# A change to a kernel

A Trainium2 kernel in raw Bass. Each change is traced through the code before it is run; then its result is given, and at the end why.

## The inputs

From the reference program:

~~~python
kernel_name = 'mk_seq_postln_d1_jaxref_r8_2de4f1'
_drawn_inputs = setup_inputs
def setup_inputs(seed: int=0):
    np.random.seed(seed)
    _w = jnp.asarray
    def _L0_attn_setup():
        import jax, jax.numpy as jnp
        import numpy as np
        B, S, D = (8, 512, 128)
        H, DK, DV, L = (8, 64, 64, 32)
        key = jax.random.key(seed)
        ks = jax.random.split(key, 6)
        x = jax.random.normal(ks[0], (B, S, D), dtype=jnp.float32)
        sd = 1.0 / np.sqrt(D)
        Wq = jax.random.normal(ks[1], (D, H * DK), dtype=jnp.float32) * sd
        Wk = jax.random.normal(ks[2], (D, H * DK), dtype=jnp.float32) * sd
        Wv = jax.random.normal(ks[3], (D, H * DV), dtype=jnp.float32) * sd
        betas = jax.random.normal(ks[4], (1, H, 1, DV), dtype=jnp.float32)
        Wo = jax.random.normal(ks[5], (H * DV, D), dtype=jnp.float32) * (1.0 / np.sqrt(H * DV))
        return {'x': x, 'Wq': Wq, 'Wk': Wk, 'Wv': Wv, 'betas': betas, 'Wo': Wo}
    _L0_attn_in = _L0_attn_setup()
    def _L0_ffn_setup():
        import jax, jax.numpy as jnp
        import numpy as np
        B, S, H, F, E = (4, 256, 128, 512, 8)
        key = jax.random.key(seed)
        ks = jax.random.split(key, 8)
        s = 1.0 / np.sqrt(H)
        sf = 1.0 / np.sqrt(F)
        return {'x': jax.random.normal(ks[0], (B, S, H), jnp.float32), 'wr': jax.random.uniform(ks[1], (H, E), jnp.float32, -s, s), 'br': jax.random.uniform(ks[2], (E,), jnp.float32, -s, s), 'w1': jax.random.uniform(ks[3], (E, H, F), jnp.float32, -s, s), 'b1': jax.random.uniform(ks[4], (E, F), jnp.float32, -s, s), 'w2': jax.random.uniform(ks[5], (E, F, H), jnp.float32, -sf, sf), 'b2': jax.random.uniform(ks[6], (E, H), jnp.float32, -sf, sf)}
    _L0_ffn_in = _L0_ffn_setup()
    _d = {'L0_attn_x': _L0_attn_in['x'], 'L0_attn_Wq': _L0_attn_in['Wq'], 'L0_attn_Wk': _L0_attn_in['Wk'], 'L0_attn_Wv': _L0_attn_in['Wv'], 'L0_attn_betas': _L0_attn_in['betas'], 'L0_attn_Wo': _L0_attn_in['Wo'], 'L0_ffn_wr': _L0_ffn_in['wr'], 'L0_ffn_br': _L0_ffn_in['br'], 'L0_ffn_w1': _L0_ffn_in['w1'], 'L0_ffn_b1': _L0_ffn_in['b1'], 'L0_ffn_w2': _L0_ffn_in['w2'], 'L0_ffn_b2': _L0_ffn_in['b2']}
    _x0 = _d['L0_attn_x']
    _d['L0_attn_x'] = jax.random.normal(jax.random.fold_in(jax.random.key(seed), 1), (1, 2048, 128), dtype=_x0.dtype)
    del _x0
    return _d
def setup_inputs(seed=0):
    import zlib
    import numpy as np
    out = dict(_drawn_inputs(seed))
    spreads = {}
    factors = {'L0_ffn_b1': 3.144}
    for name, (base, spread) in spreads.items():
        noise = np.random.default_rng([zlib.crc32(name.encode()), seed]).standard_normal(out[name].shape)
        drawn = base * np.exp(spread * noise) if base else spread * noise
        out[name] = jnp.asarray(drawn.astype(out[name].dtype))
    for name, factor in factors.items():
        out[name] = (out[name] * factor).astype(out[name].dtype)
    return out
~~~

## The kernel

This version passes the check below. Parts that the changes do not touch are left out, as marked.

~~~python
from contextlib import ExitStack
import concourse.bass as bass
from concourse import mybir
ALU = mybir.AluOpType
ACT = mybir.ActivationFunctionType
AX_X = mybir.AxisListType.X
F32 = mybir.dt.float32
I32 = mybir.dt.int32
U32 = mybir.dt.uint32
P = 128
EPS = 1e-5
def build_program(nc, x, wq, wk, wv, betas, wo, wr, br, w1, b1, w2, b2, out):
    _, S, D = x.shape
    H, DV = betas.shape[1], betas.shape[3]
    DK = wq.shape[1] // H
    L = 32
    E, _, F = w1.shape
    NT = S // P
    NP = H // 2
    HD = H * DV
    FC = F // P
    PL = P - L
    V1 = DV + 1
    NS = (S + E * (P - 1)) // P
    ROW = D + 1
    REGION = S
    DUMMY = E * REGION
    SCALE = 1.0 / float(DK) ** 0.5
# ... lines 29 to 32 left out
    routed = nc.dram_tensor("routed_rows", [DUMMY + P, ROW], F32).ap()
    with ExitStack() as ctx:
        def sb(name, shape, dt=F32):
            return ctx.enter_context(nc.sbuf_tensor(name, shape, dt))
        def sem(name):
            return ctx.enter_context(nc.semaphore(name))
        x_sb = sb("x_sb", [P, NT * D])
        wq_sb, wk_sb, wv_sb = sb("wq_sb", [P, 512]), sb("wk_sb", [P, 512]), sb("wv_sb", [P, 512])
# ... lines 41 to 47 left out
        b1_rows = sb("b1_rows", [E * FC, P])
        gate, ungate = sb("gate", [P, HD]), sb("ungate", [P, HD])
        br_bc = sb("br_bc", [P, E])
        ident = sb("ident", [P, P])
        ones = sb("ones", [P, P])
        before = sb("before", [P, P])
        mask = sb("mask", [P, P])
        ids_i = sb("ids_i", [P, NT], I32)
        e_i = sb("e_i", [P, E], I32)
        e_f = sb("e_f", [P, E])
        base_f = sb("base_f", [P, E])
        fill = sb("fill", [P, NT, ROW], I32)
        xin = sb("xin", [P, 2, D])
        xT = sb("xT", [P, 2, P])
        qT, kT = sb("qT", [P, 2, NP, P]), sb("kT", [P, 2, NP, P])
        sqT, skT = sb("sqT", [P, 2, NP, P]), sb("skT", [P, 2, NP, P])
        q_exp, q_relu = sb("q_exp", [P, HD]), sb("q_relu", [P, HD])
        k_exp, k_relu = sb("k_exp", [P, HD]), sb("k_relu", [P, HD])
        sk = sb("sk", [P, 2, HD])
        v = sb("v", [P, 2, HD])
        vg, vu = sb("vg", [P, 2, H, V1]), sb("vu", [P, 2, H, DV])
        aT = sb("aT", [P, 2, H, P])
        mem = sb("mem", [P, 2, NP, 2 * V1])
        sl, pe_, pn = sb("sl", [P, 2, H, L]), sb("pexp", [P, 2, H, L]), sb("pnorm", [P, 2, H, L])
        pblk = sb("pblk", [P, 2, H, L])
        pT = sb("pT", [P, 2, H, P])
        smax, rowsum, rrow = sb("smax", [P, H]), sb("rowsum", [P, H]), sb("rrow", [P, H])
        den, pscale = sb("den", [P, H]), sb("pscale", [P, H])
# ... lines 76 to 109 left out
        bank = [ctx.enter_context(nc.psum_tensor(f"bank{i}", [P, 512], F32)) for i in range(8)]
        QB, KB, XB, AB, OB, TB = bank[0], bank[1], bank[2], bank[3:5], bank[5:7], bank[7]
        l_x0, l_x = sem("l_x0"), sem("l_x")
# ... lines 113 to 115 left out
        c_pool, c_id = sem("c_pool"), sem("c_id")
        c_dve, c_dve1 = sem("c_dve"), sem("c_dve1")
# ... lines 118 to 132 left out
        sent = [sem(f"sent{i}") for i in range(4)]
        def counted(eng, t, lo, hi):
            if isinstance(t, int):
                return lambda d: t + d + 1
            held = {d: eng.snap(t + (d + 1)) for d in range(lo, hi + 1)}
            return lambda d: held[d]
        def wait(eng, semaphore, value):
            if isinstance(value, int) and value <= 0:
                return
            eng.wait_ge(semaphore, value)
        def token_slots(eng, slot):
            for t in range(-1, 4):
                slot(t, t % 2, None)
            with eng.Fori(2, (NT - 2) // 2) as i:
                for u in range(2):
                    slot(eng.snap(i * 2 + u), u, i)
            for t in range(NT - 2, NT + 2):
                slot(t, t % 2, None)
        def tile_in(t, d):
            return not isinstance(t, int) or 0 <= t + d < NT
        def stored_value(t, u, i):
            if i is None:
                return 16 * ((t - 3) // 2 + 1)
            return i * 16 + (16 * u - 16)
        def in_moe(k):
            return 0 <= k < NS
        def turns(k):
            return 16 * (k // 4 + 1)
        def set_block(copy, b, u):
            r = slice(L * b, L * b + L)
            return copy(pT[r, u, :, L * b:L * b + L], pblk[r, u, :, :])
        block = ctx.enter_context(nc.Block())
        @block.sync
        def _(sp):
            xv = x.rearrange("a (t p) d -> p (a t) d", p=P)
            xd = x_sb[:, :].rearrange("p (t d) -> p t d", d=D)
            sp.dma_start(xd[:, 0:2], xv[:, 0:2]).then_inc(l_x0, 16)
            sp.dma_start(wq_sb[:, :], wq).then_inc(l_wqk, 16)
            sp.dma_start(wk_sb[:, :], wk).then_inc(l_wqk, 16)
            sp.dma_start(xd[:, 2:NT], xv[:, 2:NT]).then_inc(l_x, 16)
            sp.dma_start(w1_v[:, :, 0:F], w1.rearrange("e h f -> h e f")).then_inc(l_moe, 16)
            for e in range(E):
                sp.dma_start(w2_v[:, e, 0:FC * D].rearrange("p (c n) -> p c n", c=FC),
                             w2[e].rearrange("(c p) n -> p c n", p=P)).then_inc(l_moe, 16)
            sp.wait_ge(filler, 2)
            for e in range(E):
                sp.dma_start(routed[e * REGION:(e + 1) * REGION, :].rearrange("(p j) c -> p (j c)", p=P).bitcast(I32),
                             fill[:, :, :].rearrange("p j c -> p (j c)")).then_inc(filled, 16)
            sp.dma_start(routed[DUMMY:DUMMY + P, :].bitcast(I32), fill[:, 0, :]).then_inc(filled, 16)
            sp.wait_ge(stored[0], 16 * (NT // 2))
            sp.wait_ge(stored[1], 16 * (NT // 2))
            sp.wait_ge(sched, 13)
            for k in range(NS):
                row = sp.value_load(row_i[0:1, k:k + 1], min_val=0, max_val=DUMMY)
                wait(sp, got[k % 4], turns(k - 4))
                sp.dma_start(xg[:, k * ROW:(k + 1) * ROW], routed[bass.ds(row, P), :]).then_inc(got[k % 4], 16)
        @block.gpsimd
        def _(pool):
            nc.gpsimd.memset(ones[:, :], 1.0).then_inc(c_pool, 1)
            nc.gpsimd.memset(ident[:, :], 0.0).then_inc(c_pool, 1)
            pool.wait_ge(c_pool, 2)
            nc.gpsimd.affine_select(out=ident[:, :], in_=ident[:, :], compare_op=ALU.not_equal, fill=1.0, base=0,
                                    pattern=[[-1, P]], channel_multiplier=1).then_inc(c_id, 1)
            pool.wait_ge(l_x0, 16)
            nc.gpsimd.tensor_copy(xin[:, 0, :], x_sb[:, 0:D]).then_inc(s["xin_ready"], 1)
            nc.gpsimd.affine_select(out=before[:, :], in_=ones[:, :], compare_op=ALU.is_gt, fill=0.0, base=0,
                                    pattern=[[1, P]], channel_multiplier=-1).then_inc(c_id, 1)
            nc.gpsimd.iota(ids_i[:, :], [[P, NT]], base=0, channel_multiplier=1).then_inc(c_id, 1)
            nc.gpsimd.iota(e_i[:, :], [[1, E]], base=0, channel_multiplier=0).then_inc(c_id, 1)
            nc.gpsimd.iota(seq_i[:, 0:NT], [[P, NT]], base=0, channel_multiplier=0).then_inc(c_id, 1)
            nc.gpsimd.iota(seq_i[:, NT:NT + NS], [[1, NS]], base=0, channel_multiplier=0).then_inc(c_id, 1)
            nc.gpsimd.affine_select(out=upto[:, :, :], in_=ones[0:1, 0:E * E].rearrange("p (a b) -> p a b", a=E),
                                    compare_op=ALU.is_ge, fill=0.0, base=0, pattern=[[1, E], [-1, E]],
                                    channel_multiplier=0).then_inc(c_id, 1)
            nc.gpsimd.iota(fill[:, :, D:ROW], [[0, NT]], base=4096, channel_multiplier=0).then_inc(filler, 1)
            def slot(t, u, i):
                n = counted(pool, t, -3, 1)
                w = 1 - u
                if tile_in(t, 1) and not (isinstance(t, int) and t < 0):
                    if isinstance(t, int) and t == 1:
                        pool.wait_ge(l_x, 16)
                    wait(pool, s["xT_done"], n(-1))
                    nc.gpsimd.tensor_copy(xin[:, w, :], x_sb[:, bass.ds((t + 1) * D, D)]).then_inc(s["xin_ready"], 1)
                if tile_in(t, -1):
                    wait(pool, stored[w], stored_value(t, u, i))
                    nc.gpsimd.tensor_copy(x1[:, w, D:ROW].bitcast(I32), ids_i[:, bass.ds(t - 1, 1)])
                    pool.wait_ge(s["mv_ready"], n(-1))
                    nc.gpsimd.tensor_tensor(var[:, w, :], mv[:, w, 1:2], eps[:, :], ALU.add).then_inc(s["var_ready"], 1)
                    pool.wait_ge(s["var_ready"], n(-1))
                    nc.gpsimd.tensor_tensor(rstd[:, w, :], var[:, w, :], mhalf[:, :], ALU.pow) \
                        .then_inc(s["rstd_ready"], 1)
                if tile_in(t, -2):
                    pool.wait_ge(filled, 16 * (E + 1))
                    pool.wait_ge(s["slot_ready"], n(-2))
                    nc.gpsimd.indirect_dma_start(
                        out=routed, out_offset=bass.IndirectOffsetOnAxis(ap=place_i[:, u:u + 1], axis=0),
                        in_=x1[:, u, :], in_offset=None, bounds_check=DUMMY - 1, oob_is_err=False) \
                        .then_inc(stored[u], 16)
                    wait(pool, s["cum_ready"], n(-3))
                    nc.gpsimd.tensor_tensor(cum[:, :], cum[:, :], oh[:, u, :], ALU.add).then_inc(s["cum_ready"], 1)
                if tile_in(t, 1):
                    pool.wait_ge(s["v_ready"], n(1))
                    nc.gpsimd.tensor_tensor(vg[:, w, :, 0:DV], v[:, w, :].rearrange("p (h d) -> p h d", h=H),
                                            gate[:, :].rearrange("p (h d) -> p h d", h=H), ALU.mult) \
                        .then_inc(s["vg_ready"], 1)
            pool.wait_ge(c_id, 7)
            pool.wait_ge(c_dve, 3)
            pool.wait_ge(g_dve, 2)
            token_slots(pool, slot)
            for k in range(NS + 1):
                u = k % 2
                if in_moe(k):
                    pool.wait_ge(m["ymv_ready"], k + 1)
                    nc.gpsimd.tensor_tensor(var[:, u, :], mv[:, u, 1:2], eps[:, :], ALU.add).then_inc(m["yvar_ready"], 1)
                    pool.wait_ge(m["yvar_ready"], k + 1)
                    nc.gpsimd.tensor_tensor(rstd[:, u, :], var[:, u, :], mhalf[:, :], ALU.pow) \
                        .then_inc(m["yrstd_ready"], 1)
                if in_moe(k - 1):
                    pool.wait_ge(m["ob_ready"], k)
                    nc.gpsimd.indirect_dma_start(
                        out=out.rearrange("a s d -> (a s) d"),
# ... lines 254 to 256 left out
            for j in range(4):
                pool.wait_ge(sent[j], turns(NS - 1 - (NS - 1 - j) % 4))
        @block.scalar
        def _(act):
            act.dma_start(gate[:, :], betas.rearrange("a h b d -> (a b) (h d)").to_broadcast([P, HD])) \
                .then_inc(l_beta, 16)
            act.dma_start(wv_sb[:, :], wv).then_inc(l_wv, 16)
            act.dma_start(wo_sb[:, :, :], wo.rearrange("(c p) n -> p c n", p=P)).then_inc(l_late, 16)
            act.dma_start(wr_sb[:, :], wr).then_inc(l_late, 16)
            act.dma_start(br_bc[:, :], br.rearrange("(a e) -> a e", a=1).to_broadcast([P, E])).then_inc(l_late, 16)
            act.dma_start(b1_rows[:, :], b1.rearrange("e (c p) -> (e c) p", p=P)).then_inc(l_late, 16)
            act.dma_start(b2_sb[:, :], b2.rearrange("(a e) d -> a (e d)", a=1).to_broadcast([P, E * D])) \
# ... lines 269 to 271 left out
            def slot(t, u, i):
                n = counted(act, t, -1, 1)
                w = 1 - u
                if tile_in(t, 0):
                    for g in range(2):
                        act.wait_ge(s[f"s{g}_done"], n(0))
                        sv = (QB, KB)[g][:, :].rearrange("p (h j) -> p h j", h=4)
                        for b in range(4):
                            r = slice(L * b, L * b + L)
                            last = nc.scalar.activation(sl[r, u, g:H:2, :], sv[r, :, L * b:L * b + L],
                                                        ACT.Copy)
                    last.then_inc(s["sl_ready"], 1)
                if tile_in(t, -1):
                    act.wait_ge(s["attT_done"], n(-1))
                    nc.scalar.activation(attT[:, w, :, :].rearrange("p c n -> p (c n)"), TB[:, :], ACT.Copy) \
                        .then_inc(s["attT_ready"], 1)
                if tile_in(t, 0):
                    act.wait_ge(s["sub_ready"], n(0))
                    nc.scalar.activation(pe_[:, u, :, :], sl[:, u, :, :], ACT.Exp, scale=SCALE) \
                        .then_inc(s["exp_ready"], 1)
                    act.wait_ge(s["skt_done"], n(0))
                    nc.scalar.activation(sk[:, u, :], XB[:, :], ACT.Copy).then_inc(s["sk_tok_ready"], 1)
                if tile_in(t, 1):
                    act.wait_ge(s["xT_done"], n(1))
                    nc.scalar.activation(xT[:, w, :], XB[:, 0:P], ACT.Copy).then_inc(s["xT_ready"], 1)
                    act.wait_ge(s["v_done"], n(1))
                    nc.scalar.activation(v[:, w, :], XB[:, :], ACT.Copy).then_inc(s["v_ready"], 1)
                if tile_in(t, 0):
                    act.wait_ge(s["pblk_ready"], n(0))
                    for b in (2, 3):
                        last = set_block(lambda o, a: nc.scalar.activation(o, a, ACT.Copy), b, u)
                    last.then_inc(s["pT2_ready"], 1)
                if tile_in(t, 1):
                    for c, src, raw, ex, re in (("q", QB, qT, q_exp, q_relu), ("k", KB, kT, k_exp, k_relu)):
                        act.wait_ge(s[f"{c}_done"], n(1))
                        nc.scalar.activation(raw[:, w, :, :].rearrange("p c n -> p (c n)"), src[:, :], ACT.Copy)
                        nc.scalar.activation(ex[:, :], src[:, :], ACT.Exp)
                        nc.scalar.activation(re[:, :], src[:, :], ACT.Relu).then_inc(s[f"{c}_ready"], 1)
                if tile_in(t, -1):
                    act.wait_ge(s["x1T_done"], n(-1))
                    nc.scalar.activation(x1T[:, w, :], TB[:, 0:P], ACT.Copy).then_inc(s["x1T_ready"], 1)
            token_slots(act, slot)
            act.wait_ge(sched, 13)
            act.wait_ge(l_moe, 16 * (E + 2))
            act.wait_ge(b1_ready, 1)
            for k in range(-2, NS):
                u, w = k % 2, 1 - k % 2
                if in_moe(k + 1):
                    act.wait_ge(m["xgt_done"], k + 2)
                    nc.scalar.activation(xgT[:, w, :], (XB, TB)[w][:, 0:P], ACT.Copy).then_inc(m["xgT_ready"], 1)
                if in_moe(k):
                    act.wait_ge(m["h_done"], k + 1)
# ... lines 324 to 334 left out
        def _(pe):
            def half(h):
                return slice(DK * (h % 2), DK * (h % 2) + DK)
# ... lines 338 to 340 left out
            def slot(t, u, i):
# ... lines 342 to 367 left out
                    last.then_inc(s["attT_done"], 1)
                if tile_in(t, 0):
                    pe.wait_ge(s["sk_ready"], n(0))
                    wait(pe, s["mem_ready"], n(-1))
                    for h in range(H):
                        p, g = h // 2, h % 2
                        last = nc.tensor.matmul(AB[g][:, p * PL:(p + 1) * PL], skT[half(h), u, p, :],
                                                sqT[half(h), u, p, L:P], start=True, stop=True)
                        if p == NP - 1:
                            last.then_inc(s[f"a{g}_done"], 1)
                    pe.wait_ge(s["v_ready"], n(0))
                    for p in range(NP):
                        last = nc.tensor.transpose(XB[:, p * P:(p + 1) * P], skT[:, u, p, :], ident[:, :])
                    last.then_inc(s["skt_done"], 1)
# ... lines 382 to 389 left out
                if tile_in(t, -2):
                    pe.wait_ge(s["oh_ready"], n(-2))
                    pe.wait_ge(s["a_ready"], NT if isinstance(t, int) and t >= NT else n(0))
                    wait(pe, s["cum_ready"], n(-3))
                    nc.tensor.matmul(AB[0][:, 0:E], before[:, :], oh[:, u, :], start=True, stop=False)
                    nc.tensor.matmul(AB[0][:, 0:E], ones[:, :], cum[:, :], start=False, stop=True) \
                        .then_inc(s["rank_done"], 1)
                def next_x():
                    pe.wait_ge(s["xin_ready"], n(1))
                    wait(pe, s["sk_tok_ready"], n(0))
                    nc.tensor.transpose(XB[:, 0:P], xin[:, w, :], ident[:, :]).then_inc(s["xT_done"], 1)
                if tile_in(t, 0):
                    pe.wait_ge(s["a_ready"], n(0))
                    pe.wait_ge(s["vg_ready"], n(0))
                    wait(pe, s["mem_ready"], n(-1))
                    for g in range(2):
                        for q in range(2):
                            p = 2 * g + q
                            nc.tensor.matmul(OB[g][:, q * 2 * V1:(q + 1) * 2 * V1], sqT[:, u, p, :], mem[:, u, p, :],
                                             start=(q == 0), stop=False, skip_group_check=True)
                        for h in range(4 * g, 4 * g + 4):
                            last = nc.tensor.matmul(OB[g][:, (h % 4) * V1:(h % 4 + 1) * V1], aT[:, u, h, :],
                                                    vg[:, u, h, :], start=False, stop=True, skip_group_check=True)
                        if g == 0 and tile_in(t, 1):
                            next_x()
                    last.then_inc(s["o_done"], 1)
                elif tile_in(t, 1):
                    next_x()
                if tile_in(t, 1):
                    pe.wait_ge(s["xT_ready"], n(1))
                    nc.tensor.matmul(XB[:, :], xT[:, w, :], wv_sb[:, :], start=True, stop=True).then_inc(s["v_done"], 1)
                    wait(pe, s["sl_ready"], n(0))
                    for c, dst, wt in (("q", QB, wq_sb), ("k", KB, wk_sb)):
                        for p in range(NP):
                            last = nc.tensor.matmul(dst[:, p * P:(p + 1) * P], wt[:, p * P:(p + 1) * P], xT[:, w, :],
                                                    start=True, stop=True)
                        last.then_inc(s[f"{c}_done"], 1)
                if tile_in(t, -1):
                    pe.wait_ge(s["x1_ready"], n(-1))
                    nc.tensor.transpose(TB[:, 0:P], x1[:, w, 0:D], ident[:, :]).then_inc(s["x1T_done"], 1)
                if tile_in(t, 0):
                    pe.wait_ge(s["sk_tok_ready"], n(0))
# ... lines 432 to 438 left out
            token_slots(pe, slot)
            pe.wait_ge(s["cum_ready"], NT)
            nc.tensor.matmul(TB[0:1, 0:E], ones[:, 0:1], cum[:, :], start=True, stop=True).then_inc(n_done, 1)
            nc.tensor.transpose(KB[:, 0:E * FC], b1_rows[:, :], ident[0:E * FC, 0:E * FC]).then_inc(b1_T, 1)
            pe.wait_ge(sched, 13)
            for k in range(-2, NS):
# ... lines 445 to 466 left out
        def _(dve):
            V = nc.vector
            V.memset(mhalf[:, :], -0.5).then_inc(c_dve1, 1)
            V.memset(eps[:, :], EPS).then_inc(c_dve1, 1)
            V.memset(pT[:, :, :, :], 0.0).then_inc(c_dve1, 1)
            V.memset(mem[:, :, :, :], 0.0).then_inc(c_dve1, 1)
            V.memset(cum[:, :], 0.0).then_inc(c_dve1, 1)
            V.memset(vg[:, :, :, DV:V1], 1.0).then_inc(c_dve1, 1)
            V.memset(aT[:, :, :, 0:L], 0.0).then_inc(c_dve1, 1)
            for b in range(4):
                V.memset(mask[L * b:L * b + L, 0:L * (b + 1)], 0.0).then_inc(c_dve1, 1)
                if b < 3:
                    V.memset(mask[L * b:L * b + L, L * (b + 1):P], 1.0).then_inc(c_dve1, 1)
            dve.wait_ge(c_dve1, 14)
            V.memset(mem[0:DK, 0, :, DV:V1], 1.0 / DK).then_inc(c_dve, 1)
            V.memset(mem[DK:P, 0, :, V1 + DV:2 * V1], 1.0 / DK).then_inc(c_dve, 1)
            V.memset(fill[:, :, 0:D], 0).then_inc(filler, 1)
            dve.wait_ge(g_exp, 1)
            V.tensor_scalar(ungate[:, :], gate[:, :], 1.0, None, ALU.add).then_inc(g_dve, 1)
            dve.wait_ge(g_dve, 1)
            V.reciprocal(gate[:, :], ungate[:, :]).then_inc(g_dve, 1)
            dve.wait_ge(g_dve, 2)
            V.tensor_scalar(ungate[:, :], gate[:, :], -1.0, 1.0, ALU.mult, ALU.add).then_inc(g_dve, 1)
            dve.wait_ge(c_id, 7)
            V.tensor_scalar(e_f[:, :], e_i[:, :], float(-E), None, ALU.add)
            V.tensor_copy(steps[:, :], seq_i[:, 0:NT])
            V.tensor_copy(tile_n[:, :], seq_i[:, NT:NT + NS])
            V.tensor_scalar(base_f[:, :], e_i[:, :], float(REGION), None, ALU.mult).then_inc(c_dve, 1)
            dve.wait_ge(c_dve, 3)
            dve.wait_ge(g_dve, 3)
            dve.wait_ge(l_x0, 16)
            dve.wait_ge(l_x, 16)
            def bc(ap, *shape):
                return ap.unsqueeze(2).to_broadcast(list(shape))
            def keep_earlier(g, u):
                return V.tensor_tensor(aT[:, u, g:H:2, L:P], AB[g][:, 0:4 * PL].rearrange("p (h i) -> p h i", h=4),
                                       mask[:, L:P].unsqueeze(1).to_broadcast([P, 4, PL]), ALU.mult)
            def slot(t, u, i):
                n = counted(dve, t, -2, 1)
                w = 1 - u
                def link(ins, name, d):
                    ins.then_inc(s[name], 1)
                    dve.wait_ge(s[name], n(d))
# ... lines 510 to 517 left out
                if pp:
                    if isinstance(t, int) and t == 2:
                        dve.wait_ge(l_late, 64)
                    dve.wait_ge(s["rt_done"], n(-2))
                    V.tensor_tensor(score[:, :], TB[:, 256:256 + E], br_bc[:, :], ALU.add).then_inc(s["score_ready"], 1)
                if cur:
                    dve.wait_ge(s["sl_ready"], n(0))
                    V.tensor_reduce(smax[:, :], sl[:, u, :, :], AX_X, ALU.max).then_inc(s["max_ready"], 1)
                if pp:
                    dve.wait_ge(s["score_ready"], n(-2))
# ... lines 528 to 530 left out
                    V.tensor_tensor(sl[:, u, :, :], sl[:, u, :, :], bc(smax[:, :], P, H, L), ALU.subtract) \
                        .then_inc(s["sub_ready"], 1)
                if pp:
                    dve.wait_ge(s["top_ready"], n(-2))
                    V.scalar_tensor_tensor(out=cand[:, :], in0=score[:, :], scalar=top[:, 0:1], in1=e_f[:, :],
                                           op0=ALU.is_equal, op1=ALU.mult).then_inc(s["cand_ready"], 1)
                if cur:
                    dve.wait_ge(s["v_ready"], n(0))
                    V.tensor_tensor(vu[:, u, :, :].rearrange("p h d -> p (h d)"), v[:, u, :], ungate[:, :], ALU.mult) \
                        .then_inc(s["vu_ready"], 1)
                if pp:
                    dve.wait_ge(s["cand_ready"], n(-2))
                    V.tensor_reduce(first[:, :], cand[:, :], AX_X, ALU.min).then_inc(s["first_ready"], 1)
                if cur:
                    dve.wait_ge(s["a0_done"], n(0))
                    keep_earlier(0, u)
# ... lines 547 to 549 left out
                if cur:
                    dve.wait_ge(s["a1_done"], n(0))
                    keep_earlier(1, u).then_inc(s["a_ready"], 1)
                    dve.wait_ge(s["exp_ready"], n(0))
                    V.tensor_reduce(rowsum[:, :], pe_[:, u, :, :], AX_X, ALU.add).then_inc(s["sum_ready"], 1)
                if prv:
                    dve.wait_ge(s["wo_done"], n(-1))
# ... lines 557 to 564 left out
                if pp:
                    dve.wait_ge(s["rank_done"], n(-2))
                    if prv:
                        dve.wait_ge(s["stats_ready"], n(-1))
                    V.tensor_tensor(place[:, :], AB[0][:, 0:E], base_f[:, :], ALU.add).then_inc(s["place_ready"], 1)
                elif prv:
                    dve.wait_ge(s["stats_ready"], n(-1))
# ... lines 572 to 578 left out
                if prv:
                    dve.wait_ge(s["rstd_ready"], n(-1))
                    wait(dve, stored[w], stored_value(t, u, i))
                    V.tensor_scalar(x1[:, w, 0:D], resid[:, w, :], mv[:, w, 0:1], rstd[:, w, 0:1],
                                    ALU.subtract, ALU.mult).then_inc(s["x1_ready"], 1)
                if cur:
                    dve.wait_ge(s["o_done"], n(0))
                    for g in range(2):
                        o = OB[g][:, 0:4 * V1].rearrange("p (h d) -> p h d", h=4)[:, :, DV]
                        last = V.tensor_copy(den[:, 4 * g:4 * g + 4], o)
                    link(last, "den_ready", 0)
                    dve.wait_ge(s["rrow_ready"], n(0))
                    V.tensor_tensor(pscale[:, :], den[:, :], rrow[:, :], ALU.mult).then_inc(s["pscale_ready"], 1)
                    V.reciprocal(rden[:, u, :], den[:, :])
                    dve.wait_ge(s["pscale_ready"], n(0))
                    link(V.tensor_tensor(pn[:, u, :, :], pe_[:, u, :, :], bc(pscale[:, :], P, H, L), ALU.mult),
                         "pn_ready", 0)
                    link(V.transpose(pblk[:, u, :, :], pn[:, u, :, :]), "pblk_ready", 0)
                    set_block(V.tensor_copy, 0, u)
                    set_block(V.tensor_copy, 1, u).then_inc(s["pT_ready"], 1)
                if tile_in(t, 1):
                    for c, dst, ex, re in (("q", sqT, q_exp, q_relu), ("k", skT, k_exp, k_relu)):
                        dve.wait_ge(s[f"{c}_ready"], n(1))
                        last = V.scalar_tensor_tensor(out=dst[:, w, :, :].rearrange("p c n -> p (c n)"), in0=ex[:, :],
                                                      scalar=1.0, in1=re[:, :], op0=ALU.min, op1=ALU.add)
                    last.then_inc(s["sk_ready"], 1)
                if cur:
                    dve.wait_ge(s["u_done"], n(0))
                    for g in range(2):
                        for b in range(2):
                            r, c = slice(DK * b, DK * b + DK), slice(V1 * b, V1 * b + V1)
                            upd = AB[g][:, 0:4 * V1].rearrange("p (q n) -> p q n", q=2)
                            last = V.tensor_tensor(mem[r, w, 2 * g:2 * g + 2, c], upd[r, :, c],
                                                   mem[r, u, 2 * g:2 * g + 2, c], ALU.add)
                    last.then_inc(s["mem_ready"], 1)
            token_slots(dve, slot)
            did = [0]
            def step(ins):
                did[0] += 1
                ins.then_inc(sched, 1)
                dve.wait_ge(sched, did[0])
            def row3(ap, shape, axis):
                return ap.unsqueeze(axis).to_broadcast([1, *shape])
            dve.wait_ge(n_done, 1)
# ... lines 623 to 635 left out
            V.tensor_scalar(exp_i[:, :], passed[:, :], float(E - 1), None, ALU.min)
            V.tensor_scalar(row_i[:, :], row_a[:, :], float(DUMMY), None, ALU.min).then_inc(sched, 1)
            dve.wait_ge(sched, 13)
            dve.wait_ge(l_moe, 16 * (E + 2))
            dve.wait_ge(b1_T, 1)
            V.tensor_copy(w1_v[:, :, F:W1P], KB[:, 0:E * FC].rearrange("p (e c) -> p e c", c=FC)).then_inc(b1_ready, 1)
            for k in range(-1, NS + 1):
                u, w = k % 2, 1 - k % 2
# ... lines 644 to 664 left out
_INS = ['L0_attn_x', 'L0_attn_Wq', 'L0_attn_Wk', 'L0_attn_Wv', 'L0_attn_betas', 'L0_attn_Wo', 'L0_ffn_wr', 'L0_ffn_br',
        'L0_ffn_w1', 'L0_ffn_b1', 'L0_ffn_w2', 'L0_ffn_b2']
def kernel(**inputs):
# ... lines 668 to 673 left out
    for name in _INS:
        a = _np.ascontiguousarray(inputs[name])
        arrays[f"in_{name}"] = a
        args.append(nc.dram_tensor(f"in_{name}", a.shape, _mybir.dt.from_np(a.dtype), kind="ExternalInput").ap())
    shape = inputs['L0_attn_x'].shape
    args.append(nc.dram_tensor("out_0", shape, _mybir.dt.float32, kind="ExternalOutput").ap())
# ... lines 680 to 683 left out
~~~

## The check

Each version is built for the chip and then run in the instruction-level simulator with its race detector on. The run must end, and the outputs must be finite and agree with the reference within bounds. A version can fail by a data race, a semaphore race, a deadlock, NaN or inf, wrong values, a read of memory that it has not written, or a refusal by the build. The simulator fills memory that was never written with NaN and refuses most reads of bytes that still belong to an earlier tile.

## Change 1, to the kernel above

~~~diff
--- before.py
+++ after.py
@@ -51,14 +51,14 @@
         ident = sb("ident", [P, P])
         ones = sb("ones", [P, P])
         before = sb("before", [P, P])
-        mask = sb("mask", [P, P])
+        mask = sb("mask", [PL, PL])
         ids_i = sb("ids_i", [P, NT], I32)
         e_i = sb("e_i", [P, E], I32)
         e_f = sb("e_f", [P, E])
         base_f = sb("base_f", [P, E])
         fill = sb("fill", [P, NT, ROW], I32)
         xin = sb("xin", [P, 2, D])
-        xT = sb("xT", [P, 2, P])
+        xT = sb("xT", [P, 2, L + P])
         qT, kT = sb("qT", [P, 2, NP, P]), sb("kT", [P, 2, NP, P])
         sqT, skT = sb("sqT", [P, 2, NP, P]), sb("skT", [P, 2, NP, P])
         q_exp, q_relu = sb("q_exp", [P, HD]), sb("q_relu", [P, HD])
@@ -66,7 +66,7 @@
         sk = sb("sk", [P, 2, HD])
         v = sb("v", [P, 2, HD])
         vg, vu = sb("vg", [P, 2, H, V1]), sb("vu", [P, 2, H, DV])
-        aT = sb("aT", [P, 2, H, P])
+        aT = sb("aT", [PL, 2, H, PL])
         mem = sb("mem", [P, 2, NP, 2 * V1])
         sl, pe_, pn = sb("sl", [P, 2, H, L]), sb("pexp", [P, 2, H, L]), sb("pnorm", [P, 2, H, L])
         pblk = sb("pblk", [P, 2, H, L])
@@ -159,17 +159,20 @@
         def turns(k):
             return 16 * (k // 4 + 1)
         def set_block(copy, b, u):
-            r = slice(L * b, L * b + L)
-            return copy(pT[r, u, :, L * b:L * b + L], pblk[r, u, :, :])
+            q = (b + 3) % 4 * L
+            return copy(pT[L * b:L * b + L, u, :, q:q + L], pblk[q:q + L, u, :, :])
         block = ctx.enter_context(nc.Block())
         @block.sync
         def _(sp):
             xv = x.rearrange("a (t p) d -> p (a t) d", p=P)
             xd = x_sb[:, :].rearrange("p (t d) -> p t d", d=D)
-            sp.dma_start(xd[:, 0:2], xv[:, 0:2]).then_inc(l_x0, 16)
+            def load_x(lo, hi, semaphore):
+                sp.dma_start(xd[0:PL, lo:hi], xv[L:P, lo:hi]).then_inc(semaphore, 16)
+                sp.dma_start(xd[PL:P, lo:hi], xv[0:L, lo:hi]).then_inc(semaphore, 16)
+            load_x(0, 2, l_x0)
             sp.dma_start(wq_sb[:, :], wq).then_inc(l_wqk, 16)
             sp.dma_start(wk_sb[:, :], wk).then_inc(l_wqk, 16)
-            sp.dma_start(xd[:, 2:NT], xv[:, 2:NT]).then_inc(l_x, 16)
+            load_x(2, NT, l_x)
             sp.dma_start(w1_v[:, :, 0:F], w1.rearrange("e h f -> h e f")).then_inc(l_moe, 16)
             for e in range(E):
                 sp.dma_start(w2_v[:, e, 0:FC * D].rearrange("p (c n) -> p c n", c=FC),
@@ -193,11 +196,14 @@
             pool.wait_ge(c_pool, 2)
             nc.gpsimd.affine_select(out=ident[:, :], in_=ident[:, :], compare_op=ALU.not_equal, fill=1.0, base=0,
                                     pattern=[[-1, P]], channel_multiplier=1).then_inc(c_id, 1)
-            pool.wait_ge(l_x0, 16)
+            pool.wait_ge(l_x0, 32)
             nc.gpsimd.tensor_copy(xin[:, 0, :], x_sb[:, 0:D]).then_inc(s["xin_ready"], 1)
             nc.gpsimd.affine_select(out=before[:, :], in_=ones[:, :], compare_op=ALU.is_gt, fill=0.0, base=0,
                                     pattern=[[1, P]], channel_multiplier=-1).then_inc(c_id, 1)
-            nc.gpsimd.iota(ids_i[:, :], [[P, NT]], base=0, channel_multiplier=1).then_inc(c_id, 1)
+            nc.gpsimd.iota(ids_i[:, :], [[P, NT]], base=L, channel_multiplier=1).then_inc(c_id, 1)
+            pool.wait_ge(c_id, 3)
+            nc.gpsimd.iota(ids_i[PL:P, :], [[P, NT]], base=0, channel_multiplier=1).then_inc(c_id, 1)
+            pool.wait_ge(c_id, 4)
             nc.gpsimd.iota(e_i[:, :], [[1, E]], base=0, channel_multiplier=0).then_inc(c_id, 1)
             nc.gpsimd.iota(seq_i[:, 0:NT], [[P, NT]], base=0, channel_multiplier=0).then_inc(c_id, 1)
             nc.gpsimd.iota(seq_i[:, NT:NT + NS], [[1, NS]], base=0, channel_multiplier=0).then_inc(c_id, 1)
@@ -210,7 +216,7 @@
                 w = 1 - u
                 if tile_in(t, 1) and not (isinstance(t, int) and t < 0):
                     if isinstance(t, int) and t == 1:
-                        pool.wait_ge(l_x, 16)
+                        pool.wait_ge(l_x, 32)
                     wait(pool, s["xT_done"], n(-1))
                     nc.gpsimd.tensor_copy(xin[:, w, :], x_sb[:, bass.ds((t + 1) * D, D)]).then_inc(s["xin_ready"], 1)
                 if tile_in(t, -1):
@@ -235,7 +241,7 @@
                     nc.gpsimd.tensor_tensor(vg[:, w, :, 0:DV], v[:, w, :].rearrange("p (h d) -> p h d", h=H),
                                             gate[:, :].rearrange("p (h d) -> p h d", h=H), ALU.mult) \
                         .then_inc(s["vg_ready"], 1)
-            pool.wait_ge(c_id, 7)
+            pool.wait_ge(c_id, 8)
             pool.wait_ge(c_dve, 3)
             pool.wait_ge(g_dve, 2)
             token_slots(pool, slot)
@@ -278,8 +284,8 @@
                         sv = (QB, KB)[g][:, :].rearrange("p (h j) -> p h j", h=4)
                         for b in range(4):
                             r = slice(L * b, L * b + L)
-                            last = nc.scalar.activation(sl[r, u, g:H:2, :], sv[r, :, L * b:L * b + L],
-                                                        ACT.Copy)
+                            c = (b + 1) % 4 * L
+                            last = nc.scalar.activation(sl[r, u, g:H:2, :], sv[r, :, c:c + L], ACT.Copy)
                     last.then_inc(s["sl_ready"], 1)
                 if tile_in(t, -1):
                     act.wait_ge(s["attT_done"], n(-1))
@@ -293,7 +299,8 @@
                     nc.scalar.activation(sk[:, u, :], XB[:, :], ACT.Copy).then_inc(s["sk_tok_ready"], 1)
                 if tile_in(t, 1):
                     act.wait_ge(s["xT_done"], n(1))
-                    nc.scalar.activation(xT[:, w, :], XB[:, 0:P], ACT.Copy).then_inc(s["xT_ready"], 1)
+                    nc.scalar.activation(xT[:, w, L:L + P], XB[:, 0:P], ACT.Copy)
+                    nc.scalar.activation(xT[:, w, 0:L], XB[:, PL:P], ACT.Copy).then_inc(s["xT_ready"], 1)
                     act.wait_ge(s["v_done"], n(1))
                     nc.scalar.activation(v[:, w, :], XB[:, :], ACT.Copy).then_inc(s["v_ready"], 1)
                 if tile_in(t, 0):
@@ -371,8 +378,8 @@
                     wait(pe, s["mem_ready"], n(-1))
                     for h in range(H):
                         p, g = h // 2, h % 2
-                        last = nc.tensor.matmul(AB[g][:, p * PL:(p + 1) * PL], skT[half(h), u, p, :],
-                                                sqT[half(h), u, p, L:P], start=True, stop=True)
+                        last = nc.tensor.matmul(AB[g][0:PL, p * PL:(p + 1) * PL], skT[half(h), u, p, 0:PL],
+                                                sqT[half(h), u, p, 0:PL], start=True, stop=True)
                         if p == NP - 1:
                             last.then_inc(s[f"a{g}_done"], 1)
                     pe.wait_ge(s["v_ready"], n(0))
@@ -408,8 +415,8 @@
                             nc.tensor.matmul(OB[g][:, q * 2 * V1:(q + 1) * 2 * V1], sqT[:, u, p, :], mem[:, u, p, :],
                                              start=(q == 0), stop=False, skip_group_check=True)
                         for h in range(4 * g, 4 * g + 4):
-                            last = nc.tensor.matmul(OB[g][:, (h % 4) * V1:(h % 4 + 1) * V1], aT[:, u, h, :],
-                                                    vg[:, u, h, :], start=False, stop=True, skip_group_check=True)
+                            last = nc.tensor.matmul(OB[g][0:PL, (h % 4) * V1:(h % 4 + 1) * V1], aT[:, u, h, :],
+                                                    vg[0:PL, u, h, :], start=False, stop=True, skip_group_check=True)
                         if g == 0 and tile_in(t, 1):
                             next_x()
                     last.then_inc(s["o_done"], 1)
@@ -417,11 +424,11 @@
                     next_x()
                 if tile_in(t, 1):
                     pe.wait_ge(s["xT_ready"], n(1))
-                    nc.tensor.matmul(XB[:, :], xT[:, w, :], wv_sb[:, :], start=True, stop=True).then_inc(s["v_done"], 1)
+                    nc.tensor.matmul(XB[:, :], xT[:, w, 0:P], wv_sb[:, :], start=True, stop=True).then_inc(s["v_done"], 1)
                     wait(pe, s["sl_ready"], n(0))
-                    for c, dst, wt in (("q", QB, wq_sb), ("k", KB, wk_sb)):
+                    for c, dst, wt, o in (("q", QB, wq_sb, L), ("k", KB, wk_sb, 0)):
                         for p in range(NP):
-                            last = nc.tensor.matmul(dst[:, p * P:(p + 1) * P], wt[:, p * P:(p + 1) * P], xT[:, w, :],
+                            last = nc.tensor.matmul(dst[:, p * P:(p + 1) * P], wt[:, p * P:(p + 1) * P], xT[:, w, o:o + P],
                                                     start=True, stop=True)
                         last.then_inc(s[f"{c}_done"], 1)
                 if tile_in(t, -1):
@@ -472,12 +479,11 @@
             V.memset(mem[:, :, :, :], 0.0).then_inc(c_dve1, 1)
             V.memset(cum[:, :], 0.0).then_inc(c_dve1, 1)
             V.memset(vg[:, :, :, DV:V1], 1.0).then_inc(c_dve1, 1)
-            V.memset(aT[:, :, :, 0:L], 0.0).then_inc(c_dve1, 1)
-            for b in range(4):
-                V.memset(mask[L * b:L * b + L, 0:L * (b + 1)], 0.0).then_inc(c_dve1, 1)
-                if b < 3:
-                    V.memset(mask[L * b:L * b + L, L * (b + 1):P], 1.0).then_inc(c_dve1, 1)
-            dve.wait_ge(c_dve1, 14)
+            for b in range(3):
+                V.memset(mask[L * b:L * b + L, L * b:PL], 1.0).then_inc(c_dve1, 1)
+                if b > 0:
+                    V.memset(mask[L * b:L * b + L, 0:L * b], 0.0).then_inc(c_dve1, 1)
+            dve.wait_ge(c_dve1, 11)
             V.memset(mem[0:DK, 0, :, DV:V1], 1.0 / DK).then_inc(c_dve, 1)
             V.memset(mem[DK:P, 0, :, V1 + DV:2 * V1], 1.0 / DK).then_inc(c_dve, 1)
             V.memset(fill[:, :, 0:D], 0).then_inc(filler, 1)
@@ -487,20 +493,20 @@
             V.reciprocal(gate[:, :], ungate[:, :]).then_inc(g_dve, 1)
             dve.wait_ge(g_dve, 2)
             V.tensor_scalar(ungate[:, :], gate[:, :], -1.0, 1.0, ALU.mult, ALU.add).then_inc(g_dve, 1)
-            dve.wait_ge(c_id, 7)
+            dve.wait_ge(c_id, 8)
             V.tensor_scalar(e_f[:, :], e_i[:, :], float(-E), None, ALU.add)
             V.tensor_copy(steps[:, :], seq_i[:, 0:NT])
             V.tensor_copy(tile_n[:, :], seq_i[:, NT:NT + NS])
             V.tensor_scalar(base_f[:, :], e_i[:, :], float(REGION), None, ALU.mult).then_inc(c_dve, 1)
             dve.wait_ge(c_dve, 3)
             dve.wait_ge(g_dve, 3)
-            dve.wait_ge(l_x0, 16)
-            dve.wait_ge(l_x, 16)
+            dve.wait_ge(l_x0, 32)
+            dve.wait_ge(l_x, 32)
             def bc(ap, *shape):
                 return ap.unsqueeze(2).to_broadcast(list(shape))
             def keep_earlier(g, u):
-                return V.tensor_tensor(aT[:, u, g:H:2, L:P], AB[g][:, 0:4 * PL].rearrange("p (h i) -> p h i", h=4),
-                                       mask[:, L:P].unsqueeze(1).to_broadcast([P, 4, PL]), ALU.mult)
+                return V.tensor_tensor(aT[:, u, g:H:2, :], AB[g][0:PL, 0:4 * PL].rearrange("p (h i) -> p h i", h=4),
+                                       mask[:, :].unsqueeze(1).to_broadcast([PL, 4, PL]), ALU.mult)
             def slot(t, u, i):
                 n = counted(dve, t, -2, 1)
                 w = 1 - u
@@ -534,10 +540,6 @@
                     dve.wait_ge(s["top_ready"], n(-2))
                     V.scalar_tensor_tensor(out=cand[:, :], in0=score[:, :], scalar=top[:, 0:1], in1=e_f[:, :],
                                            op0=ALU.is_equal, op1=ALU.mult).then_inc(s["cand_ready"], 1)
-                if cur:
-                    dve.wait_ge(s["v_ready"], n(0))
-                    V.tensor_tensor(vu[:, u, :, :].rearrange("p h d -> p (h d)"), v[:, u, :], ungate[:, :], ALU.mult) \
-                        .then_inc(s["vu_ready"], 1)
                 if pp:
                     dve.wait_ge(s["cand_ready"], n(-2))
                     V.tensor_reduce(first[:, :], cand[:, :], AX_X, ALU.min).then_inc(s["first_ready"], 1)
@@ -582,6 +584,10 @@
                     V.tensor_scalar(x1[:, w, 0:D], resid[:, w, :], mv[:, w, 0:1], rstd[:, w, 0:1],
                                     ALU.subtract, ALU.mult).then_inc(s["x1_ready"], 1)
                 if cur:
+                    dve.wait_ge(s["v_ready"], n(0))
+                    V.tensor_tensor(vu[:, u, :, :].rearrange("p h d -> p (h d)"), v[:, u, :], ungate[:, :], ALU.mult) \
+                        .then_inc(s["vu_ready"], 1)
+                if cur:
                     dve.wait_ge(s["o_done"], n(0))
                     for g in range(2):
                         o = OB[g][:, 0:4 * V1].rearrange("p (h d) -> p h d", h=4)[:, :, DV]
@@ -596,12 +602,12 @@
                     link(V.transpose(pblk[:, u, :, :], pn[:, u, :, :]), "pblk_ready", 0)
                     set_block(V.tensor_copy, 0, u)
                     set_block(V.tensor_copy, 1, u).then_inc(s["pT_ready"], 1)
+                def sigma(c, dst, ex, re):
+                    dve.wait_ge(s[f"{c}_ready"], n(1))
+                    return V.scalar_tensor_tensor(out=dst[:, w, :, :].rearrange("p c n -> p (c n)"), in0=ex[:, :],
+                                                  scalar=1.0, in1=re[:, :], op0=ALU.min, op1=ALU.add)
                 if tile_in(t, 1):
-                    for c, dst, ex, re in (("q", sqT, q_exp, q_relu), ("k", skT, k_exp, k_relu)):
-                        dve.wait_ge(s[f"{c}_ready"], n(1))
-                        last = V.scalar_tensor_tensor(out=dst[:, w, :, :].rearrange("p c n -> p (c n)"), in0=ex[:, :],
-                                                      scalar=1.0, in1=re[:, :], op0=ALU.min, op1=ALU.add)
-                    last.then_inc(s["sk_ready"], 1)
+                    sigma("q", sqT, q_exp, q_relu)
                 if cur:
                     dve.wait_ge(s["u_done"], n(0))
                     for g in range(2):
@@ -611,6 +617,8 @@
                             last = V.tensor_tensor(mem[r, w, 2 * g:2 * g + 2, c], upd[r, :, c],
                                                    mem[r, u, 2 * g:2 * g + 2, c], ALU.add)
                     last.then_inc(s["mem_ready"], 1)
+                if tile_in(t, 1):
+                    sigma("k", skT, k_exp, k_relu).then_inc(s["sk_ready"], 1)
             token_slots(dve, slot)
             did = [0]
             def step(ins):
~~~

### Trace

1. Inventory, in diff order.
- `mask` becomes [96,96], `xT` [P,2,160], `aT` [96,2,H,96].
- `set_block` reads `pblk` from another 32-partition block.
- `x` loads split in two, so `l_x0` and `l_x` each reach 32.
- `ids_i` takes two iotas, so `c_id` totals 8.
- `sl` copies from column block (b+1)%4.
- `xT` gets two ACT copies from XB.
- `AB[g]` scores and the `OB[g]` aT product shrink to 96 partitions; v and k use `xT` offset 0, q offset 32.
- `c_dve1` target is 11; `keep_earlier` is resized.
- `vu` moves to after `x1`; the k sigma and `sk_ready` move behind `mem_ready`.

2. Token layout. `xd[0:PL] <- xv[L:P]` and `xd[PL:P] <- xv[0:L]`: partitions 0..95 hold tokens 32..127, partitions 96..127 hold 0..31. The XB transpose has those as columns. `xT[:, w, L:L+P]` takes all of them, and `xT[:, w, 0:L]` takes XB columns 96..127, tokens 0..31. So columns 0..127 are tokens 0..127 (natural), and 32..159 are rotated. All 160 columns are written before `xT_ready`, which sits on the second copy. ACT is strict FIFO, so it covers the first. v and k are natural, q rotated.

3. Are ids consistent with the rows? The full iota gives 32+p+128t, correct for p 0..95. The second, on 96..127, gives 0..31 if the channel term counts from the slice's first partition. The Trainium skill does not say; that reading is the ordinary one for an operand starting at partition 96. The overlapping writes are separated by `pool.wait_ge(c_id, 3)`. `x_sb`, `x1` and `ids_i` share the rotation. Ranks within an expert change order only, and the output scatter goes by stored id.

4. `c_id` count: ident 1, before 2, ids 3, ids 4, e_i 5, seq 6 and 7, upto 8. Pool and DVE wait for 8. A PE wait may be in the omitted lines; the PE uses ident and `before`, still increments 1 and 2, so an old threshold would still cover what it covered before.

5. `l_x0` count: two DMAs of 16 make 32, and pool and DVE wait for exactly 32. Same for `l_x`. Only a full total is waited for, so partial counts of two DMAs do not mislead. Each load writes disjoint partitions.

6. `c_dve1`: mhalf, eps, pT, mem, cum, vg are 6. Mask: b=0 one, b=1 two, b=2 two, giving 5. Total 11, matching. Mask coverage: row block 0 columns 0..95; row block 1 columns 0..31 zero and 32..95 one; row block 2 columns 0..63 zero and 64..95 one. All written.

7. Earlier-block attention. Key partition block b is token block b; query column block c is token block c+1. Keep when c+1>b, so c>=b: the mask. Key block 3 serves no later query in the tile, and query block 0 has no earlier key. AB columns 0..383 on partitions 0..95 are written by four matmuls per bank and read the same way. `aT` is fully written for its [96,4,96] half per g, so the removed zero memset leaves no unwritten bytes.

8. OB product. lhsT `aT[:, u, h, :]` is K=96, M=96, and rhs is `vg[0:PL]`, K=96; the output is 96 partitions by 65 columns. The first mem matmul, `start=(q == 0)` over 128 partitions, clears all four quadrants; q=1 overwrites its own columns. The aT matmul then adds on quadrants 0..2. Is quadrant 3 readable without a stop? It keeps the mem product, which is right for token block 0. The skill's PSUM page says `last_mm` has no observable effect, and the matmuls carry `skip_group_check=True`. `den` reads finite written data there.

9. Local scores. Query partition block b is token block (b+1)%4; keys in QB/KB columns are natural, and `c = (b + 1) % 4 * L` picks the matching keys. The score matmul is omitted; the `(h j)` view with j=128 spans the full bank.

10. `set_block`. `pblk` block q holds keys of token block (q+1)%4 on partitions and rotated queries in the free dim. Target partitions are natural key block b; columns are query block q=(b+3)%4, with (q+1)%4=b. For b=0,1,2,3, q=96,0,32,64. Both operands start at multiples of 32 with 32 partitions and one input, so no two-SBUF-input quadrant clash. Off-block zeros in `pT` come from the memset, and the same four blocks are overwritten every turn. ACT reads after `pblk_ready`, DVE after its own link. `vu`, natural by key, matches `pT`'s partitions. Reuse of `pblk[u]` is two slots later, governed by the same semaphores for whole tiles.

11. Moved `vu`. It takes its `v_ready` wait along. Could PE need `vu_ready` before something DVE waits for earlier? DVE now waits `wo_done`, `stats_ready` and `rstd_ready` of t-1 first. The consumer is partly left out; its partner `pT_ready` comes later in the DVE slot, so a consumer needing both cannot be stalled newly. v reuse: slot t writes v for t+1 after `v_done`, which PE reaches after `a_ready` of t, which DVE gives after all of slot t-1, `vu(t-1)` included. In slot 2, `vu` of tile 1 is covered by `a_ready` 3.

12. Moved k sigma. PE's slot t+1 waits `sk_ready` n(0) then `mem_ready` n(-1); DVE gives mem first, then sk. `u_done` of t follows q/k matmuls on PE that need only `xT_ready` and `sl_ready`. At t=-1, no cur: q then k, `sk_ready` 1. Middle t=5: q for 6, mem for 5, k for 6, `sk_ready` 7. At t=15, mem only. `q_exp` rewrite in slot t+1 follows `q_done`, which PE gives after waiting `sk_ready(t+1)`; both sigmas precede it. Does the late k sigma overwrite `skT[w]` in use? Its last readers are in PE slot t-1, before `o_done(t)`, already waited.

13. `sk` transposes use `skT`, natural, and XB is unchanged; the memory update pairs natural `sk` with natural `vg`. `pn`, `rowsum` and `den` are all rotated by query. Space falls: `aT` loses 2048 bytes and `mask` 128, `xT` gains 256.

14. Forecast: no fault follows from the printed lines. The riskiest new access is the cross-block copy into `pT`, closed by `q = (b + 3) % 4 * L` with both starts on 32 and the `pblk_ready` wait. Residual risk lies in the sliced iota and omitted PE lines. A pass is expected.

Verdict before the run: it passes the check (chance of passing: 85 in 100).

### Result

The version passed the check.

## Why change 1 passed

A near version failed with a data race:

~~~text
RaceCondition: Serialization hazard (Pool instruction with Q7 core 6 writing SBUF partitions 96-111 then Pool instruction with Q7 core 0 writing SBUF partitions 96-111): the earlier instruction is Pool instruction #10 and engine Pool is only synchronized with Pool instructions through #6 when the current instruction issues; two Q7 cores both reading, or both writing, the same 16 SBUF partitions at the same time can corrupt data and hang the Pool engine (seen on trn2 hardware). Make the Pool engine wait for the earlier instruction's completion before it issues the current one.
Earlier instruction:
[cut]
~~~

From that version to this one:

~~~diff
--- before.py
+++ after.py
@@ -201,6 +201,8 @@
             nc.gpsimd.affine_select(out=before[:, :], in_=ones[:, :], compare_op=ALU.is_gt, fill=0.0, base=0,
                                     pattern=[[1, P]], channel_multiplier=-1).then_inc(c_id, 1)
-            nc.gpsimd.iota(ids_i[0:PL, :], [[P, NT]], base=L, channel_multiplier=1)
+            nc.gpsimd.iota(ids_i[:, :], [[P, NT]], base=L, channel_multiplier=1).then_inc(c_id, 1)
+            pool.wait_ge(c_id, 3)
             nc.gpsimd.iota(ids_i[PL:P, :], [[P, NT]], base=0, channel_multiplier=1).then_inc(c_id, 1)
+            pool.wait_ge(c_id, 4)
             nc.gpsimd.iota(e_i[:, :], [[1, E]], base=0, channel_multiplier=0).then_inc(c_id, 1)
             nc.gpsimd.iota(seq_i[:, 0:NT], [[P, NT]], base=0, channel_multiplier=0).then_inc(c_id, 1)
@@ -240,5 +242,5 @@
                                             gate[:, :].rearrange("p (h d) -> p h d", h=H), ALU.mult) \
                         .then_inc(s["vg_ready"], 1)
-            pool.wait_ge(c_id, 7)
+            pool.wait_ge(c_id, 8)
             pool.wait_ge(c_dve, 3)
             pool.wait_ge(g_dve, 2)
@@ -492,5 +494,5 @@
             dve.wait_ge(g_dve, 2)
             V.tensor_scalar(ungate[:, :], gate[:, :], -1.0, 1.0, ALU.mult, ALU.add).then_inc(g_dve, 1)
-            dve.wait_ge(c_id, 7)
+            dve.wait_ge(c_id, 8)
             V.tensor_scalar(e_f[:, :], e_i[:, :], float(-E), None, ALU.add)
             V.tensor_copy(steps[:, :], seq_i[:, 0:NT])
~~~

The easiest place to break is the second `iota` on `ids_i[PL:P, :]`. By the settled rule, Q7 cores count from the operand's start partition, so there core 0 writes partitions 96-111. Pool instructions starting at partition 0 write them with core 6.

The near version issued that iota with no wait. Its first iota, on `ids_i[0:PL, :]`, uses cores 0 to 5 only, so the message's "Q7 core 6" must come from an earlier full-height instruction, likely the `before` affine_select. It need not touch `ids_i`: the message states the rule by 16 SBUF partitions, not by tensor. The GPSIMD page agrees that consecutive Pool instructions are no barrier between cores.

`pool.wait_ge(c_id, 3)` now waits for ident, `before` and the full iota. It also orders the two overlapping writes of `ids_i`. `pool.wait_ge(c_id, 4)` guards the other side, where core 6 of `e_i` would follow core 0; removing it alone is not run. The starting kernel's printed Pool compute operands all start at partition 0, so each core kept the same partitions.

The full iota's extra increment makes eight, matched by both `wait_ge(c_id, 8)` lines. The simulator pass does not prove the chip behaviour.

The trace in hindsight. The forecast was right. Step 3 decided it only in part: it credited `pool.wait_ge(c_id, 3)` with separating overlapping writes, but never asked which Q7 core writes partitions 96-111, and gave no reason for `pool.wait_ge(c_id, 4)`. Step 4's count of 8 holds. The `c_dve1` total of 11, the `pblk` starts 96, 0, 32, 64 and the 2048, 128 and 256 bytes all recount. The pass settles step 3's doubt about the sliced iota's values in the simulator. Step 4 on the PE wait, step 9 on the score matmul and step 11 on the consumer of `vu` rested on left-out lines.

To carry over. When a change adds a Pool compute instruction whose operand starts at a partition other than 0, map its Q7 cores from that start and check for a completion wait or an explicit drain both before and after it against neighbours in which another core reads the same 16 partitions that it reads, or writes the same 16 partitions that it writes, even in other tensors.
